# A change to a kernel

A Trainium2 kernel in raw Bass. Each change is traced through the code before it is run; then its result is given, and at the end why.

## The inputs

From the reference program:

~~~python
kernel_name = 'mk_prb_d1_jaxref_r4_e2324d'
_drawn_inputs = setup_inputs
def setup_inputs(seed: int=0):
    np.random.seed(seed)
    _w = jnp.asarray
    def _L0_attn_setup():
        import jax, jax.numpy as jnp
        import numpy as np
        import math
        N_HEADS = 16
        DIM = 256
        B, S = (2, 512)
        def _split_heads(x, n_heads):
            b, s, d = x.shape
            dh = d // n_heads
            return x.reshape(b, s, n_heads, dh).transpose(0, 2, 1, 3)
        key = jax.random.key(seed)
        ks = jax.random.split(key, 9)
        std = 0.02
        inp = {'query': jax.random.normal(ks[0], (B, S, DIM), dtype=jnp.float32), 'mask': jnp.ones((B, S), dtype=jnp.int64), 'q_w': jax.random.normal(ks[1], (DIM, DIM), dtype=jnp.float32) * std, 'q_b': jnp.zeros((DIM,), dtype=jnp.float32), 'k_w': jax.random.normal(ks[2], (DIM, DIM), dtype=jnp.float32) * std, 'k_b': jnp.zeros((DIM,), dtype=jnp.float32), 'v_w': jax.random.normal(ks[3], (DIM, DIM), dtype=jnp.float32) * std, 'v_b': jnp.zeros((DIM,), dtype=jnp.float32), 'out_w': jax.random.normal(ks[4], (DIM, DIM), dtype=jnp.float32) * std, 'out_b': jnp.zeros((DIM,), dtype=jnp.float32)}
        return inp
    _L0_attn_in = _L0_attn_setup()
    def _L0_ffn_setup():
        import jax, jax.numpy as jnp
        import numpy as np
        FP8_MAX = 448.0
        def quant_fp8(x):
            amax = jnp.max(jnp.abs(x)).astype(jnp.float32)
            scale = jnp.minimum(FP8_MAX / jnp.maximum(amax, 1e-12), FP8_MAX)
            x_fp8 = jnp.clip(x * scale, -FP8_MAX, FP8_MAX).astype(jnp.float8_e4m3fn)
            return (x_fp8, 1.0 / scale)
        key = jax.random.key(seed)
        k1, k2, k3 = jax.random.split(key, 3)
        B, S, IN, OUT = (4, 2048, 256, 256)
        input = jax.random.normal(k1, (B, S, IN), dtype=jnp.float32)
        bound = 1.0 / np.sqrt(IN)
        weight = jax.random.uniform(k2, (OUT, IN), dtype=jnp.float32, minval=-bound, maxval=bound)
        bias = jax.random.uniform(k3, (OUT,), dtype=jnp.float32, minval=-bound, maxval=bound)
        return {'input': input, 'weight': weight, 'bias': bias}
    _L0_ffn_in = _L0_ffn_setup()
    _d = {'L0_attn_query': _L0_attn_in['query'], 'L0_attn_mask': _L0_attn_in['mask'], 'L0_attn_q_w': _L0_attn_in['q_w'], 'L0_attn_q_b': _L0_attn_in['q_b'], 'L0_attn_k_w': _L0_attn_in['k_w'], 'L0_attn_k_b': _L0_attn_in['k_b'], 'L0_attn_v_w': _L0_attn_in['v_w'], 'L0_attn_v_b': _L0_attn_in['v_b'], 'L0_attn_out_w': _L0_attn_in['out_w'], 'L0_attn_out_b': _L0_attn_in['out_b'], 'L0_ffn_weight': _L0_ffn_in['weight'], 'L0_ffn_bias': _L0_ffn_in['bias']}
    _x0 = _d['L0_attn_query']
    _d['L0_attn_query'] = jax.random.normal(jax.random.fold_in(jax.random.key(seed), 1), (1, 4096, 256), dtype=_x0.dtype)
    del _x0
    return _d
def setup_inputs(seed=0):
    import zlib
    import numpy as np
    out = dict(_drawn_inputs(seed))
    spreads = {'L0_attn_q_b': (0.0, 0.8),
     'L0_attn_k_b': (0.0, 0.8),
     'L0_attn_v_b': (0.0, 0.316),
     'L0_attn_out_b': (0.0, 0.1)}
    factors = {'L0_attn_q_w': 8.0, 'L0_attn_k_w': 8.0, 'L0_attn_v_w': 8.0}
    for name, (base, spread) in spreads.items():
        noise = np.random.default_rng([zlib.crc32(name.encode()), seed]).standard_normal(out[name].shape)
        drawn = base * np.exp(spread * noise) if base else spread * noise
        out[name] = jnp.asarray(drawn.astype(out[name].dtype))
    for name, factor in factors.items():
        out[name] = (out[name] * factor).astype(out[name].dtype)
    return out
~~~

## The kernel

This version passes the check below. Parts that the changes do not touch are left out, as marked.

~~~python
from contextlib import ExitStack
import concourse.bass as bass
from concourse import mybir
ALU = mybir.AluOpType
ACT = mybir.ActivationFunctionType
AX = mybir.AxisListType
F32 = mybir.dt.float32
BF16 = mybir.dt.bfloat16
F32R = mybir.dt.float32r
I32 = mybir.dt.int32
P = 128
HEADS = 16
EPS = 1e-5
FP8_MAX = 448.0
FP8_MIN_NORMAL = 2.0 ** -6
ROUND_TO_3_BITS = 1.5 * 2.0 ** 20
EXPONENT_BITS = 0x7F800000
PARTS = 2
Q_TERMS = (0, 0, 1)
K_TERMS = (0, 1, 0)
TERMS = len(Q_TERMS)
GROUPS = 2
GROUP = 64
OVERFLOW_MARGIN = 2.0 ** 10
HEADROOM = 16.0
LOG2E = 1.4426950408889634
ONE_BITS = 0x3F800000
MANTISSA_BITS = 0x007FFFFF
EXP_BIAS = 1013270912.0
POLY = (-0.1511656492948532, 12.309608459472656, 23.089841842651367, 37.712982177734375)
LEAD = 3
WIDE = 2
BUFS = 3
RING = 16
VCOLS = 32
def program(nc, x, wq, bq, wk, bk, wv, bv, wo, bo, wf, bf, out):
    _, S, D = x.shape
    DH = D // HEADS
    KD = D // P
    NT = S // P
    CHUNK = 512
    CT = CHUNK // P
    NCH = S // CHUNK
    QB = 4
    UQ = QB * CHUNK
    UNITS = S // UQ
    KT = S // P
    STEPS = UNITS * KT
    UT = UQ // P
    KROWS = TERMS * DH
    STACK = KROWS + PARTS
    UG = UQ // GROUPS
    GT = UG // P
    LOADS = 16 * GROUPS * TERMS
    BLOCKS = P // (PARTS * UT)
    ROW_LOADS = 16 * GROUPS * PARTS * BLOCKS
    D_ROWS = (KT // 2 - 1, KT - 1)
    A_ROWS = [kt for kt in range(KT) if kt not in D_ROWS]
    D_SLOTS = ((2, 4, 6, 14), (16, 24, 26, 34))
    D_SUM = (23, 43)
    HALF = 2 * CHUNK
    MAX_SLOTS = (36, 38)
    UT4 = QB * len(A_ROWS)
    UE = UT4 // WIDE
    HT, HE = UNITS * UT4, UNITS * UE
    AK = CHUNK // UT
    SCALE = float(DH) ** -0.5
    UNIT = LOG2E * 2.0 ** 23
    NH1 = HEADS + 1
    assert (KD, UNITS, DH, KROWS, RING % WIDE, HT % RING, HE % BUFS, UT4 % WIDE) == (2, 2, 16, 48, 0, 0, 0, 0)
    q_dram = nc.dram_tensor("q_parts", [PARTS, NH1 * DH, S], F32, kind="Internal").ap()
    k_dram = nc.dram_tensor("k_parts", [PARTS, NH1 * DH, S], F32, kind="Internal").ap()
    xnT_dram = nc.dram_tensor("xnT_copy", [P, KD, S], F32, kind="Internal").ap()
    with ExitStack() as ctx:
        def sb(name, shape, dt=F32):
            return ctx.enter_context(nc.sbuf_tensor(name, shape, dt))
        def sem(name):
            return ctx.enter_context(nc.semaphore(name))
# ... lines 79 to 81 left out
        v_all = sb("v_all", [P, NT, D])
        d_probs = sb("d_probs", [P, QB * CHUNK])
        w_sb = {n: sb(f"w_{n}", [P, KD, D]) for n in "of"}
        for at, n in enumerate("qkv"):
            w_sb[n] = d_probs[:, at * KD * D:(at + 1) * KD * D].rearrange("p (k n) -> p k n", k=KD)
        qk_bias = sb("qk_bias", [P, 2, KD])
        bv_sb = d_probs[:, 3 * KD * D:].rearrange("p (t d) -> p t d", t=2)
        bo_sb = sb("bo_sb", [P, 2, D])
        bf_sb = sb("bf_sb", [P, 2, D])
# ... lines 91 to 99 left out
        out_scale = sb("out_scale", [P, 1])
        powers = sb("powers", [P, HALF])
        bits = sb("bits", [P, HALF])
        PART_WORDS = PARTS * CHUNK
        parts = {2 + i: t.rearrange("p (a c) -> p a c", a=PARTS) for i, t in enumerate((powers, bits))}
        q_st = sb("q_st", [P, S // GROUPS])
        k_st = sb("k_st", [P, S])
        q_mm, k_mm = q_st.bitcast(F32R), k_st.bitcast(F32R)
        q_top, k_top = (t.bitcast(BF16).rearrange("p (c two) -> p c two", two=2)[:, :, 1] for t in (q_st, k_st))
        v_st = sb("v_st", [P, KT, VCOLS])
        probs = sb("probs", [P, RING * CHUNK])
        xnc = [probs[:, i * CT * D:(i + 1) * CT * D].rearrange("p (t d) -> p t d", t=CT) for i in range(2)]
        xnTc = [probs[:, (2 + i) * CT * D:(3 + i) * CT * D].rearrange("p (k c) -> p k c", k=KD) for i in range(2)]
        xnT_again = [probs[:, i * CT * D:(i + 1) * CT * D].rearrange("p (k c) -> p k c", k=KD) for i in range(4)]
        for at, i in enumerate((4, 5, 0, 1)):
            words = probs[:, 4 * CT * D + at * PART_WORDS:4 * CT * D + (at + 1) * PART_WORDS]
            parts[i] = words.rearrange("p (a c) -> p a c", a=PARTS)
        mcol = sb("mcol", [P, UT])
        mpart = sb("mpart", [P, S // CHUNK])
        neg = sb("neg", [P, PARTS, UT])
        neg_full = sb("neg_full", [P, UT])
        neg_row = sb("neg_row", [P, PARTS * UT])
        o_sb = sb("o_sb", [P, CHUNK])
        o_junk = sb("o_junk", [P, CHUNK])
        o_inf = sb("o_inf", [P, UNITS * HEADS])
        rden = sb("rden", [P, UT])
        all_ok = sb("all_ok", [P, 2])
        flag = sb("flag", [1, 1], I32)
        xq = w_sb["f"][:, :, :].rearrange("p k n -> p (k n)")
        qt = [sb("qt0", [P, CHUNK]), sb("qt1", [P, CHUNK]), o_junk]
        x8T = sb("x8T", [P, KD, S], BF16)
        w8T = sb("w8T", [P, KD, D], BF16)
        cx = xnc[0]
        ctxT = xnTc[0]
        y_sb = [parts[2 + i][:, 0, :].bitcast(BF16)[:, 0:CHUNK] for i in range(2)]
        res = [o_sb, o_junk]
        o_out = [qt[0], qt[1]]
        banks = ctx.enter_context(nc.psum_tensor("banks", [P, 8, CHUNK], F32))
        acc = banks[:, 6, :]
        misc = banks[:, 7, :]
        x_in = [sem("x_in_first"), sem("x_in_rest")]
        q_scaled = sem("q_scaled")
# ... lines 142 to 175 left out
        xq_in = sem("xq_in")
        xq_used = sem("xq_used")
        quant_chain = sem("quant_chain")
        class Pass:
            def __init__(self, tag, full):
                self.full = full
                self.q_in = [sem(f"{tag}_q_in{i}") for i in range(2)]
# ... lines 183 to 186 left out
                self.exp_done = sem(f"{tag}_exp_done")
                self.pv_done = sem(f"{tag}_pv_done")
                self.acc_free = sem(f"{tag}_acc_free")
                self.misc_full = sem(f"{tag}_misc_full")
# ... lines 191 to 194 left out
                self.d_chain = sem(f"{tag}_d_chain")
                self.d_ready = sem(f"{tag}_d_ready")
                self.max_jobs = UT * (S // CHUNK) if full else 1
                self.unit_jobs = QB * len(D_ROWS) + self.max_jobs
                self.head_jobs = UNITS * self.unit_jobs
        first = Pass("a", False)
        second = Pass("b", True)
        LO_0, SAVED_0, V_0 = 4, 16, 4
        EXP_0 = 2 * HE
        PV_0 = STEPS
        ACC_0 = 1
        OUT_0 = 16
        FIRST_MAX = (3, 4)
        TURN_FIRST = 5
        def bank_of(o, par):
            return banks[:, 2 + 2 * par + o, :]
        def buffer_of(o, par, n=None):
            return 2 * (par if n is None else n % 3) + o
        def saved_in_half_1(i, uses):
            return SAVED_0 + (32 * (NCH // 2) if i < 4 else 0) + 16 * uses
        def exp_of(tile):
            return tile // WIDE
        SUM_ORDER = []
        for e in range(UE):
            SUM_ORDER += [(e, i, None, kt) for i, kt in enumerate(A_ROWS) if exp_of(QB * i + QB - 1) == e]
            SUM_ORDER += [(e, None, d, D_ROWS[d]) for d in range(len(D_ROWS)) if D_SUM[d] == e]
        WHOLE = [(i, d) for _, i, d, _ in SUM_ORDER]
        SUM_OF_A = {i: pos for pos, (i, _) in enumerate(WHOLE) if i is not None}
        SUM_OF_D = {d: pos for pos, (_, d) in enumerate(WHOLE) if d is not None}
        def ring_user(tile):
            before, t = divmod(tile - RING, HT)
            u, r = divmod(t, UT4)
            return before * STEPS + u * KT + SUM_OF_A[r // QB]
        tok = "(t p) d -> p t d"
        x_v = x.rearrange("b s d -> (b s) d").rearrange(tok, p=P)
        out_v = out.rearrange("b s d -> (b s) d").rearrange(tok, p=P)
        block = ctx.enter_context(nc.Block())
        @block.sync
        def _(sp):
            wn = {"q": wq, "k": wk, "v": wv, "o": wo, "f": wf}
            def load_w(n):
                sp.dma_start(w_sb[n][:, :, :], wn[n].rearrange("(k p) n -> p k n", p=P)).then_inc(w_in[n], 16)
            def load_x(t0, t1, s):
                sp.dma_start(x_all[:, t0:t1, :], x_v[:, t0:t1, :]).then_inc(s, 16)
# ... lines 239 to 243 left out
            load_w("v")
            for i, b in enumerate((bq, bk)):
                sp.dma_start(qk_bias[:, i, :], b.rearrange("(k p) -> p k", p=P),
                             allow_slow_non_contiguous=True).then_inc(bias_in, 16)
# ... lines 248 to 267 left out
            def save_parts(n, cc, par, half):
                cols = bass.ds(cc * CHUNK + par * UQ, CHUNK)
                for o in range(2):
# ... lines 271 to 276 left out
                    if half == 0:
                        sp.dma_start(dram[HEADS * DH:NH1 * DH], buf[0:DH, :, :]).then_inc(saved, 16)
            def save_chunk(cc, par):
                n = cc * 2 + par
                sp.wait_ge(lo_done, n * 2 + (LO_0 + 1))
                sp.dma_start(xnT_dram[:, :, bass.ds(n * CHUNK, CHUNK)], xnTc[par][:, :, :]
                             ).then_inc(xT_saved[par], 16)
                save_parts(n, cc, par, 0)
# ... lines 285 to 287 left out
            def load_xT(n):
                sp.dma_start(xnT_again[n % 4][:, :, :], xnT_dram[:, :, n * CHUNK:(n + 1) * CHUNK]
                             ).then_inc(xT_back[n % 4], 16)
# ... lines 291 to 311 left out
            def load_k(c, head, half):
                rows, cols = bass.ds(head * DH, DH), slice(half * (S // 2), (half + 1) * (S // 2))
                for i_term, i in enumerate(K_TERMS):
                    for g in range(GROUPS):
                        at = g * GROUP + i_term * DH
                        sp.dma_start(k_st[at:at + DH, cols], k_dram[i, rows, cols]).then_inc(c.k_in[half], 16)
            def load_rows(c, u, count):
                sp.wait_ge(c.row_ready, count)
# ... lines 320 to 326 left out
            def load_first_head(c):
                for u in range(2):
                    load_k(c, 0, u)
                    load_q(c, 0, u)
# ... lines 331 to 345 left out
            for i in range(6):
                sp.wait_ge(parts_saved[i], saved_in_half_1(i, len(range(i // 2, NCH, 3))))
            def attend(c):
                if c.full:
                    load_first_head(c)
                    load_rows(c, 0, 1)
                with sp.Fori(0, HEADS) as h:
                    nxt = sp.snap(h + 1)
                    if not c.full:
                        sp.wait_ge(xq_used, h + 1)
                        half_cols = xnT_dram.rearrange("p k s -> p (k s)")
                        sp.dma_start(xq, half_cols[:, bass.ds(h * CHUNK, CHUNK)]).then_inc(xq_in, 16)
                    load_rows(c, 1, h * 2 + 2)
                    sp.wait_ge(c.st_done, h * HE + UE)
                    load_q(c, nxt, 0)
                    sp.wait_ge(c.st_done, h * HE + (exp_of(UT4 + UT4 // 2 - 1) + 1))
                    load_k(c, nxt, 0)
                    if not c.full:
                        load_rows(c, 0, h * 2 + 3)
                    sp.wait_ge(c.st_done, h * HE + HE)
                    load_k(c, nxt, 1)
                    load_q(c, nxt, 1)
                    if c.full:
                        load_rows(c, 0, h * 2 + 3)
                for u in range(2):
                    sp.wait_ge(c.q_in[u], LOADS * NH1)
                    sp.wait_ge(c.k_in[u], LOADS * NH1)
# ... lines 373 to 386 left out
        def _(pool):
            count = [0]
            def constant(ins):
                count[0] += 1
                ins.then_inc(consts, 1)
                pool.wait_ge(consts, count[0])
# ... lines 393 to 402 left out
            def stage_chunk(n, par):
                pool.tensor_copy(xnc[par][:, :, :], xn_all[:, bass.ds(n * CT, CT), :]).then_inc(xnc_ready, 1)
# ... lines 405 to 412 left out
            RMAX = bass.bass_isa.ReduceOp.max
# ... lines 414 to 416 left out
            def attend(c):
                with pool.Fori(0, HEADS) as h:
                    for half in range(2):
                        pool.wait_ge(c.pv_done, h * STEPS + (PV_0 - STEPS) + KT + (half + 1) * (KT // 2))
                        rows = slice(half * (KT // 2), (half + 1) * (KT // 2))
                        src = v_all.rearrange("p (c u i) d -> p u c i d", u=UNITS, i=CT)[:, half]
                        pool.tensor_copy(v_st[:, rows, 0:DH].rearrange("p (c i) d -> p c i d", i=CT),
                                         src[:, :, :, bass.ds(h * DH, DH)]).then_inc(c.v_in[half], 1)
# ... lines 425 to 431 left out
        def _(act):
            def root(g):
                act.wait_ge(var_ready, g + 1)
                act.activation(ln[:, 1, :], ln[:, 0, :], ACT.Sqrt).then_inc(root_ready, 1)
            def copy_turned(n, par, save_count):
                for k in range(KD):
                    act.wait_ge(turned, n * 2 + (k + 1))
                    if k == 0:
                        act.wait_ge(xT_saved[par], save_count)
                    act.activation(xnTc[par][:, k, :], banks[:, k, :], ACT.Copy).then_inc(xT_ready, 1)
            def high(n, cc, par, o, half):
                i = buffer_of(o, par, n - NCH if half else None)
                act.wait_ge(parts_saved[i], saved_in_half_1(i, (n - NCH) // 3) if half else cc * 32 + SAVED_0)
                act.wait_ge(qk_done, n * 2 + (o + 1))
                act.activation(parts[i][:, 0, :].bitcast(F32R), bank_of(o, par), ACT.Identity,
                               bias=qk_bias[:, o, half:half + 1]).then_inc(hi_done, 1)
# ... lines 448 to 471 left out
            for i in (4, 5, 0, 1):
                act.wait_ge(parts_saved[i], saved_in_half_1(i, len(range(i // 2, NCH, 3))))
            def attend(c):
                def exps(h, e):
                    tile = e * WIDE
                    at = tile % RING * CHUNK
                    act.wait_ge(c.st_done, h * HE + (e + 1))
                    used = max(ring_user(i) for i in range(tile, tile + WIDE))
                    act.wait_ge(c.pv_done, h * STEPS + (PV_0 + used + 1))
                    bank = WIDE * (e % BUFS)
                    act.activation(probs[:, at:at + WIDE * CHUNK].rearrange("p (t c) -> p t c", t=WIDE),
                                   banks[:, bank:bank + WIDE, :], ACT.Exp, scale=1.0 / UNIT).then_inc(c.exp_done, 1)
                if c.full:
                    with act.Fori(0, HEADS) as h:
                        for e in range(HE):
                            exps(h, e)
                else:
                    for h in range(HEADS):
                        for e in range(HE):
                            exps(h, e)
                for e in range(LEAD):
                    exps(HEADS, e)
# ... lines 494 to 496 left out
            with act.If(ok < P):
                attend(second)
                act.wait_ge(second.exp_done, EXP_0 + HEADS * HE + LEAD)
                act.sem_inc(pass2_end, 1)
                act.wait_ge(pass2_end, 3)
            with act.Fori(0, NT // 4) as g:
                act.wait_ge(c_turned, g + 1)
                act.activation(cx[:, :, :], ctx_all[:, bass.ds(g * 4, 4), :], ACT.Copy).then_inc(cx_ready, 1)
                for b in range(2):
                    act.wait_ge(c_turned, g + 2)
                    act.activation(ctxT[:, b, :], banks[:, b, :], ACT.Copy).then_inc(cT_ready, 1)
        @block.vector
        def _(dve):
            links = [0]
            def link(ins):
                links[0] += 1
                ins.then_inc(ln_chain, 1)
                dve.wait_ge(ln_chain, links[0])
            def make_scale(i):
                g, r, s, inv = (fscale[:, i, j:j + 1] for j in range(4))
                link(dve.tensor_scalar(g, amax_all[:, i:i + 1], 1e-12, None, ALU.max))
                link(dve.reciprocal(r, g))
                link(dve.tensor_scalar(s, r, FP8_MAX, FP8_MAX, ALU.mult, ALU.min))
                link(dve.reciprocal(inv, s))
            def quantise(dst, src, s, step):
                y, c, r = (t[:, :] for t in qt)
                step(dve.tensor_scalar(y, src, s, None, ALU.mult))
                step(dve.tensor_scalar(c.bitcast(I32), y.bitcast(I32), EXPONENT_BITS, None, ALU.bitwise_and))
                step(dve.tensor_scalar(c, c, FP8_MIN_NORMAL, ROUND_TO_3_BITS, ALU.max, ALU.mult))
                step(dve.tensor_tensor(r, y, c, ALU.add))
                step(dve.tensor_tensor(y, r, c, ALU.subtract))
                return dve.tensor_scalar(dst, y, FP8_MAX, -FP8_MAX, ALU.min, ALU.max)
            LN_LINKS = 8
            done = [0]
            def ln_step(g, ins):
                done[0] += 1
                ins.then_inc(ln_chain, 1)
                dve.wait_ge(ln_chain, g * LN_LINKS + done[0])
            def row_stats(g):
                done[0] = 0
                for i in range(8):
                    last = dve.bn_stats(stats[:, i, :], x_all[:, bass.ds(g * 8 + i, 1), :].rearrange("p o d -> p (o d)"))
                ln_step(g, last)
            def normalise_rows(g):
                def step(ins):
                    ln_step(g, ins)
# ... lines 543 to 565 left out
            def remainders(n, par, half, outputs=(0, 1)):
                for o in outputs:
                    buf = parts[buffer_of(o, par, n - NCH if half else None)]
                    dve.wait_ge(hi_done, n * 2 + (o + 1))
                    dve.scalar_tensor_tensor(out=buf[:, 1, :].bitcast(F32R), in0=bank_of(o, par),
                                             scalar=qk_bias[:, o, half:half + 1], in1=buf[:, 0, :],
                                             op0=ALU.add, op1=ALU.subtract).then_inc(lo_done, 1)
            def values(n):
                for b in range(2):
                    dve.wait_ge(v_mm, n * 2 + (b + 1))
                    dve.tensor_tensor(v_all[:, bass.ds(n * CT + 2 * b, 2), :],
                                      banks[:, 6 + b, :].rearrange("p (t d) -> p t d", t=2), bv_sb[:, :, :],
                                      ALU.add).then_inc(v_done, 1)
# ... lines 579 to 594 left out
            def largest_of_x(g):
                link(dve.tensor_reduce(amax[:, 0, g:g + 1], xn_all[:, g * 8:(g + 1) * 8, :], AX.XY, ALU.max,
                                       apply_absolute_value=True))
            def largest():
                dve.wait_ge(w_in["f"], 16)
                dve.tensor_reduce(amax[:, 0, 7:8], amax[:, 0, 0:4], AX.X, ALU.max)
                dve.tensor_reduce(amax[:, 1, 7:8], wf_flat, AX.X, ALU.max, apply_absolute_value=True
                                  ).then_inc(amax_ready, 1)
            def quantise_weight():
                dve.wait_ge(lo_done, LO_0 + 4 * NCH)
                quantise(w8T[:, :, :].rearrange("p k n -> p (k n)"), wf_flat, fscale[:, 1, 2:3], link
                         ).then_inc(xq_used, 1)
                dve.wait_ge(xq_used, 1)
            QUANT_STEPS = 6
            D_STEPS = 5
            qn = [0]
            def attend(c):
                MAX_LINKS = 3 + c.full * UT
                SUM_LINKS = 2 if c.full else 3
                HEAD_LINKS = 2 * (MAX_LINKS + SUM_LINKS)
                def chain(ins, count):
                    ins.then_inc(c.chain, 1)
                    dve.wait_ge(c.chain, count)
                def maxima(job0, link0):
                    if c.full:
                        with dve.Fori(0, UT) as i:
                            for kb in range(S // CHUNK):
                                dve.wait_ge(c.misc_full, i * (S // CHUNK) + (job0 + kb + 1))
                                dve.tensor_reduce(mpart[:, kb:kb + 1], misc, AX.X, ALU.max).then_inc(c.misc_free, 1)
                            dve.wait_ge(c.misc_free, i * (S // CHUNK) + (job0 + S // CHUNK))
                            chain(dve.tensor_reduce(mcol[:, bass.ds(i, 1)], mpart[:, :], AX.X, ALU.max),
                                  i + (link0 + 1))
                        link0 = link0 + UT
                    else:
                        some_maxima(job0)
                        dve.wait_ge(c.misc_free, job0 + c.max_jobs)
                    minus_maxima(link0)
                def some_maxima(job):
                    dve.wait_ge(c.misc_full, job + 1)
                    dve.tensor_reduce(mcol[:, :], misc.rearrange("p (t k) -> p t k", t=UT), AX.X, ALU.max
                                      ).then_inc(c.misc_free, 1)
                def minus_maxima(link0):
                    above = 0.0 if c.full else HEADROOM * UNIT
                    chain(dve.tensor_scalar(neg_full[:, :], mcol[:, :], -1.0, -above, ALU.mult, ALU.add), link0 + 1)
                    chain(dve.tensor_copy(neg[:, 0, :].bitcast(F32R), neg_full[:, :]), link0 + 2)
                    chain(dve.tensor_tensor(neg[:, 1, :].bitcast(F32R), neg_full[:, :], neg[:, 0, :], ALU.subtract),
                          link0 + 3)
                    dve.transpose(neg_row[:, :], neg[:, :, :].rearrange("p a t -> p (a t)")).then_inc(c.row_ready, 1)
                def take_sums(h, u, link0):
                    dve.wait_ge(c.pv_done, h * STEPS + (PV_0 + (u + 1) * KT))
                    dve.transpose(o_sb[:, :], acc).then_inc(c.acc_free, 1)
                    dve.wait_ge(c.acc_free, h * 2 + (u + 1 + ACC_0))
                    if not c.full:
                        chain(dve.scalar_tensor_tensor(out=o_junk[:, :], in0=o_sb[:, :], scalar=OVERFLOW_MARGIN,
                                                       in1=zeros[:, :].to_broadcast([P, CHUNK]), op0=ALU.mult,
                                                       op1=ALU.mult, accum_out=o_inf[:, bass.ds(h * 2 + u, 1)]),
                              link0 + 1)
                def d_exponentials(h, u, d, half, job):
                    done = (u * len(D_ROWS) + d) * 2 + half
                    steps = h * (UNITS * len(D_ROWS) * 2 * D_STEPS) + done * D_STEPS
                    words, tops = bits.bitcast(I32), powers.bitcast(I32)
                    result = d_probs[:, half * HALF:(half + 1) * HALF]
                    if d or half:
                        dve.wait_ge(c.d_ready, h * (UNITS * len(D_ROWS) * 2) + done)
                    for i in range(2):
                        dve.wait_ge(c.misc_full, job + (i + 1))
                        dve.tensor_scalar(words[:, i * CHUNK:(i + 1) * CHUNK], misc, -EXP_BIAS, EXP_BIAS,
                                          ALU.max, ALU.add).then_inc(c.misc_free, 1)
                    dve.wait_ge(c.misc_free, job + 2)
                    dve.tensor_scalar(tops[:, :], words[:, :], EXPONENT_BITS, None, ALU.bitwise_and
                                      ).then_inc(c.d_chain, 1)
                    dve.wait_ge(c.d_chain, steps + 1)
                    dve.tensor_scalar(words[:, :], words[:, :], MANTISSA_BITS, ONE_BITS, ALU.bitwise_and,
                                      ALU.bitwise_or).then_inc(c.d_chain, 1)
                    dve.wait_ge(c.d_chain, steps + 2)
                    if d and not half:
                        dve.wait_ge(c.pv_done, h * STEPS + (PV_0 + u * KT + SUM_OF_D[d - 1] + 1))
                    dve.scalar_tensor_tensor(out=result, in0=bits[:, :], scalar=POLY[0], in1=bits[:, :],
                                             op0=ALU.add, op1=ALU.mult).then_inc(c.d_chain, 1)
                    for j in (1, 2):
                        dve.wait_ge(c.d_chain, steps + (2 + j))
                        dve.scalar_tensor_tensor(out=result, in0=result, scalar=POLY[j], in1=bits[:, :],
                                                 op0=ALU.add, op1=ALU.mult).then_inc(c.d_chain, 1)
                    dve.wait_ge(c.d_chain, steps + D_STEPS)
                    dve.scalar_tensor_tensor(out=result, in0=result, scalar=POLY[3], in1=powers[:, :],
                                             op0=ALU.add, op1=ALU.mult).then_inc(c.d_ready, 1)
                def normalise(h, u, link0):
                    sums = o_sb[:, :].rearrange("p (t v) -> p t v", v=VCOLS)
                    chain(dve.reciprocal(rden[:, :], sums[:, :, DH]), link0 + 1)
                    dst = ctx_all.rearrange("p (c u i) d -> p c u i d", u=UNITS, i=CT)
                    for cc in range(NCH // 2):
                        tiles = slice(cc * CT, (cc + 1) * CT)
                        last = dve.tensor_tensor(dst[:, cc, u, :, bass.ds(h * DH, DH)], sums[:, tiles, 0:DH],
                                                 rden[:, tiles].unsqueeze(2).to_broadcast([P, CT, DH]), ALU.mult)
                    last.then_inc(c.chain, 1)
                if not c.full:
                    for n in range(NCH):
                        if n == TURN_FIRST:
                            dve.wait_ge(c.misc_free, c.max_jobs)
                            minus_maxima(0)
                        remainders(NCH + n, n % 2, 1, (0,))
# ... lines 696 to 702 left out
                    make_scale(0)
                    make_scale(1)
                    link(dve.tensor_tensor(out_scale[:, :], fscale[:, 0, 3:4], fscale[:, 1, 3:4], ALU.mult))
                    for i in (2, 3):
                        dve.wait_ge(parts_saved[i], saved_in_half_1(i, len(range(i // 2, NCH, 3))))
                    quantise_weight()
                else:
                    maxima(0, 0)
                JOB0 = c.max_jobs
                with dve.Fori(0, HEADS) as h:
                    job = h * c.head_jobs + JOB0
                    lk = h * HEAD_LINKS + MAX_LINKS
                    for d in range(len(D_ROWS)):
                        for half in range(2):
                            d_exponentials(h, 0, d, half, job + (QB * d + 2 * half))
                    maxima(job + QB * len(D_ROWS), lk)
                    take_sums(h, 0, lk + MAX_LINKS)
                    normalise(h, 0, lk + (MAX_LINKS + SUM_LINKS - 2))
                    job = job + c.unit_jobs
                    for d in range(len(D_ROWS)):
                        for half in range(2):
                            d_exponentials(h, 1, d, half, job + (QB * d + 2 * half))
                    lk = lk + (MAX_LINKS + SUM_LINKS)
                    maxima(job + QB * len(D_ROWS), lk)
                    if not c.full:
                        dve.wait_ge(xq_in, h * 16 + 16)
                        qn[0] = 0
                        def qstep(ins):
                            qn[0] += 1
                            ins.then_inc(quant_chain, 1)
                            dve.wait_ge(quant_chain, h * QUANT_STEPS + qn[0])
                        quantise(x8T[:, :, :].rearrange("p k s -> p (k s)")[:, bass.ds(h * CHUNK, CHUNK)], xq,
                                 fscale[:, 0, 2:3], qstep).then_inc(xq_used, 1)
                        two = x_all[:, bass.ds(h * 2, 2), :]
                        qstep(dve.tensor_tensor(two, two, bo_sb[:, :, :], ALU.add))
                    take_sums(h, 1, lk + MAX_LINKS)
                    normalise(h, 1, lk + (MAX_LINKS + SUM_LINKS - 2))
                dve.wait_ge(c.chain, HEADS * HEAD_LINKS + MAX_LINKS)
            attend(first)
            link(dve.tensor_reduce(all_ok[:, 0:1], o_inf[:, :], AX.X, ALU.add))
            dve.tensor_scalar(all_ok[:, 1:2], all_ok[:, 0:1], 0.0, None, ALU.is_equal).then_inc(flag_ok, 1)
            dve.wait_ge(flag_sum, 1)
            dve.tensor_copy(flag[0:1, 0:1], misc[0:1, 0:1]).then_inc(flag_ready, 1)
            dve.wait_ge(flag_ready, 1)
            ok = dve.value_load(flag[0:1, 0:1], min_val=0, max_val=P)
            with dve.If(ok < P):
                attend(second)
                dve.wait_ge(second.misc_free, HEADS * second.head_jobs + second.max_jobs)
                dve.sem_inc(pass2_end, 1)
                dve.wait_ge(pass2_end, 3)
            with dve.Fori(0, NT // 4) as g:
                for b in range(2):
                    dve.wait_ge(out_ready, g * 2 + (b + 1))
                    dve.wait_ge(ffn_done, g * 2 + (b + 1))
                    dve.scalar_tensor_tensor(out=y_sb[b], in0=banks[:, 4 + b, :], scalar=out_scale[:, 0:1],
                                             in1=bf_sb[:, :, :].rearrange("p t d -> p (t d)"), op0=ALU.mult,
                                             op1=ALU.add).then_inc(y_done, 1)
# ... lines 760 to 769 left out
        def _(pe):
# ... lines 771 to 773 left out
            def turn(n, par):
                pe.wait_ge(xnc_ready, n)
                turn_tiles(xnc[par])
            def turn_tiles(src):
                for k in range(KD):
                    for j in range(CT):
                        last = pe.transpose(banks[:, k, j * P:(j + 1) * P], src[:, j, k * P:(k + 1) * P],
                                            ident[:, :])
                    last.then_inc(turned, 1)
            def chunk_columns(xT, o):
                return xT.rearrange("f (i j p) -> f j i p", i=CT, j=QB) if o == 0 else xT
            def project(n, par, half, xT, outputs=(0, 1)):
                for o in outputs:
                    pe.wait_ge(lo_done, n * 2 + (LO_0 - 4 + o + 1))
                    for k in range(KD):
                        last = pe.matmul(bank_of(o, par),
                                         w_sb["qk"[o]][:, k, half * P:(half + 1) * P],
                                         chunk_columns(xT[:, k, :], o), start=(k == 0), stop=(k == KD - 1))
                    last.then_inc(qk_done, 1)
# ... lines 793 to 816 left out
            def attend(c):
                def misc_job(job, ready):
                    if ready:
                        pe.wait_ge(c.misc_free, job)
                def max_part(u, g, job, count, ready=True):
                    if g == 0:
                        misc_job(job, ready)
                    else:
                        pe.wait_ge(c.max_half, count)
                    rows = slice(g * GROUP, g * GROUP + KROWS)
                    for t in range(GT):
                        at, to = u * UG + t * P, (g * GT + t) * AK
                        last = pe.matmul(misc[:, to:to + AK], q_top[rows, at:at + P], k_top[rows, 0:AK],
                                         start=True, stop=True)
                    last.then_inc(c.misc_full if g == GROUPS - 1 else c.max_half, 1)
                def all_max_jobs(u, job0, loads, first_unit=False):
                    for s in (c.q_in[u], *c.k_in):
                        pe.wait_ge(s, loads)
                    for i in range(UT):
                        g, t = divmod(i, GT)
                        rows, at = slice(g * GROUP, g * GROUP + KROWS), u * UG + t * P
                        for kb in range(S // CHUNK):
                            if i or kb or not first_unit:
                                pe.wait_ge(c.misc_free, job0 + (i * (S // CHUNK) + kb))
                            pe.matmul(misc, q_mm[rows, at:at + P], k_mm[rows, kb * CHUNK:(kb + 1) * CHUNK],
                                      start=True, stop=True).then_inc(c.misc_full, 1)
                def scores(h, e, before_unit=None):
                    nxt, e = divmod(e, HE)
                    u, r0 = e // UE, e % UE * WIDE
                    if r0 == 0:
                        if before_unit:
                            before_unit(u, nxt)
                        pe.wait_ge(c.row_in[u], h * ROW_LOADS + ROW_LOADS * (1 + nxt))
                        pe.wait_ge(c.q_in[u], h * LOADS + LOADS * (1 + nxt))
                    pe.wait_ge(c.exp_done, h * HE + (EXP_0 + nxt * HE + e - BUFS + 1))
                    for r in range(r0, r0 + WIDE):
                        i, qb = divmod(r, QB)
                        if u == 0 and r % (UT4 // 2) == 0:
                            pe.wait_ge(c.k_in[r // (UT4 // 2)], h * LOADS + LOADS * (1 + nxt))
                        last = score_tile(banks[:, WIDE * (e % BUFS) + r - r0, :], A_ROWS[i], u, qb)
                    last.then_inc(c.st_done, 1)
                def score_tile(out, kt, u, qb):
                    blocks = q_mm[:, u * UG:(u + 1) * UG].rearrange("k (c j x) -> k j c x", j=QB // GROUPS, x=P)
                    rows = slice(qb % GROUPS * GROUP, qb % GROUPS * GROUP + STACK)
                    return pe.matmul(out, k_mm[rows, kt * P:(kt + 1) * P], blocks[rows, qb // GROUPS],
                                     start=True, stop=True)
                def d_scores(h, u, d, qb, job):
                    pe.wait_ge(c.misc_free, job)
                    if u == 0 and qb == 0:
                        pe.wait_ge(c.k_in[D_ROWS[d] // (KT // 2)], h * LOADS + LOADS)
                    score_tile(misc, D_ROWS[d], u, qb).then_inc(c.misc_full, 1)
                def weighted_sum(h, u, n):
                    e, i, d, kt = SUM_ORDER[n]
                    first_one, last_one = n == 0, n == len(SUM_ORDER) - 1
                    if first_one:
                        pe.wait_ge(c.acc_free, h * 2 + (u + ACC_0))
                    if u == 0 and kt in (0, KT // 2):
                        pe.wait_ge(c.v_in[kt // (KT // 2)], h + 1)
                    if d is None:
                        pe.wait_ge(c.exp_done, h * HE + (EXP_0 + u * UE + exp_of(QB * i + QB - 1) + 1))
                        for qb in range(QB):
                            at = (u * UT4 + QB * i + qb) % RING * CHUNK
                            last = pe.matmul(banks[VCOLS * qb:VCOLS * (qb + 1), 6, :], v_st[:, kt, :],
                                             probs[:, at:at + CHUNK], start=first_one, stop=last_one,
                                             tile_position=(0, VCOLS * qb))
                    else:
                        pe.wait_ge(c.d_ready, h * (UNITS * len(D_ROWS) * 2) + (u * len(D_ROWS) + d + 1) * 2)
                        for qb in range(QB):
                            last = pe.matmul(banks[VCOLS * qb:VCOLS * (qb + 1), 6, :], v_st[:, kt, :],
                                             d_probs[:, qb * CHUNK:(qb + 1) * CHUNK], start=False,
                                             stop=False, tile_position=(0, VCOLS * qb))
                    last.then_inc(c.pv_done, 1)
                if c.full:
                    all_max_jobs(0, 0, LOADS, True)
                else:
                    for n in range(NCH):
                        pe.wait_ge(xT_back[n % 4], 16 * (n // 4 + 1))
                        project(NCH + n, n % 2, 1, xnT_again[n % 4], (0,))
                        project(NCH + n, n % 2, 1, xnT_again[n % 4], (1,))
                        if n in FIRST_MAX:
                            g = FIRST_MAX.index(n)
                            if g == 0:
                                pe.wait_ge(c.q_in[0], LOADS)
                                pe.wait_ge(c.k_in[0], LOADS)
                                pe.wait_ge(v_done, V_0 + 2 * NCH)
                            max_part(0, g, 0, 1, ready=False)
                JOB0 = c.max_jobs
                for e in range(LEAD):
                    if e in (1, 2) and not c.full:
                        pe.wait_ge(lo_done, LO_0 + 4 * NCH - 2 * (2 - e))
                    scores(0, e)
                with pe.Fori(0, HEADS) as h:
                    D_JOBS = QB * len(D_ROWS)
                    job_of = [h * c.head_jobs + (JOB0 + u * c.unit_jobs) for u in range(UNITS)]
                    jobs = {}
                    for u in range(UNITS):
                        for d, slots in enumerate(D_SLOTS):
                            for qb, e in enumerate(slots):
                                jobs[u * UE + e] = (
                                    lambda u=u, d=d, qb=qb: d_scores(h, u, d, qb, job_of[u] + (QB * d + qb)))
                        if not c.full:
                            for g, e in enumerate(MAX_SLOTS):
                                jobs[u * UE + e] = lambda u=u, g=g: max_part(1 - u, g, job_of[u] + D_JOBS, h * 2 + (2 + u))
                    def maximum_first(u, nxt):
                        j0 = job_of[1 - u] + D_JOBS
                        all_max_jobs(u, j0, h * LOADS + LOADS * (1 + nxt))
                    for e in range(HE):
                        scores(h, e + LEAD, maximum_first if c.full else None)
                        u = e // UE
                        if not c.full and e % UE == MAX_SLOTS[0]:
                            pe.wait_ge(c.q_in[1 - u], h * LOADS + LOADS * (1 + u))
                            pe.wait_ge(c.k_in[0], h * LOADS + LOADS * (1 + u))
                        if e in jobs:
                            jobs[e]()
                        for n, entry in enumerate(SUM_ORDER):
                            if entry[0] == e % UE:
                                weighted_sum(h, u, n)
                pe.wait_ge(c.exp_done, EXP_0 + HEADS * HE + LEAD)
            attend(first)
            pe.wait_ge(first.misc_free, HEADS * first.head_jobs + first.max_jobs)
            pe.wait_ge(flag_ok, 1)
            pe.matmul(misc[0:1, 0:1], all_ok[:, 1:2], ones[:, :], start=True, stop=True).then_inc(flag_sum, 1)
            pe.wait_ge(flag_ready, 1)
            ok = pe.value_load(flag[0:1, 0:1], min_val=0, max_val=P)
            with pe.If(ok < P):
                attend(second)
                pe.wait_ge(second.misc_free, HEADS * second.head_jobs + second.max_jobs)
                pe.sem_inc(pass2_end, 1)
                pe.wait_ge(pass2_end, 3)
            pe.wait_ge(w_in["o"], 16)
            with pe.Fori(0, NT // 4) as g:
                pe.wait_ge(cx_ready, g + 1)
                for b in range(2):
                    for j in range(2):
                        for k in range(KD):
                            last = pe.transpose(banks[:, b, (2 * k + j) * P:(2 * k + j + 1) * P],
                                                cx[:, 2 * b + j, k * P:(k + 1) * P], ident[:, :])
                last.then_inc(c_turned, 1)
                for b in range(2):
                    pe.wait_ge(y_done, g * 2 + (b + 1))
                    for j in range(2):
                        for k in range(KD):
                            last = pe.matmul(banks[:, 4 + b, j * D:(j + 1) * D],
                                             x8T[:, k, bass.ds(g * (4 * P) + (2 * b + j) * P, P)], w8T[:, k, :],
                                             start=(k == 0), stop=(k == KD - 1))
# ... lines 962 to 971 left out
_INS = ["L0_attn_query", "L0_attn_q_w", "L0_attn_q_b", "L0_attn_k_w", "L0_attn_k_b", "L0_attn_v_w", "L0_attn_v_b",
        "L0_attn_out_w", "L0_attn_out_b", "L0_ffn_weight", "L0_ffn_bias"]
def kernel(**inputs):
# ... lines 975 to 980 left out
    for name in _INS:
# ... lines 982 to 986 left out
        args.append(nc.dram_tensor(f"in_{name}_dram", a.shape, _mybir.dt.from_np(a.dtype), kind="ExternalInput").ap())
    shape = inputs["L0_attn_query"].shape
    args.append(nc.dram_tensor("out_0_dram", shape, _mybir.dt.float32, kind="ExternalOutput").ap())
# ... lines 990 to 993 left out
~~~

## The check

Each version is built for the chip and then run in the instruction-level simulator with its race detector on. The run must end, and the outputs must be finite and agree with the reference within bounds. A version can fail by a data race, a semaphore race, a deadlock, NaN or inf, wrong values, a read of memory that it has not written, or a refusal by the build. The simulator fills memory that was never written with NaN and refuses most reads of bytes that still belong to an earlier tile.

## Change 1, to the kernel above

~~~diff
--- before.py
+++ after.py
@@ -56,10 +56,12 @@
     ROW_LOADS = 16 * GROUPS * PARTS * BLOCKS
     D_ROWS = (KT // 2 - 1, KT - 1)
     A_ROWS = [kt for kt in range(KT) if kt not in D_ROWS]
-    D_SLOTS = ((2, 4, 6, 14), (16, 24, 26, 34))
-    D_SUM = (23, 43)
+    D_SLOTS = ((2, 4, 6, 14), (16, 24, 38, 40))
+    D_PIECES = 4
+    D_SUM = ((23, 25, 27, 29), (49, 51, 53, 55))
     HALF = 2 * CHUNK
-    MAX_SLOTS = (36, 38)
+    MAX_SLOTS = (34, 36)
+    BEFORE_MAX = 3 * QB // 2
     UT4 = QB * len(A_ROWS)
     UE = UT4 // WIDE
     HT, HE = UNITS * UT4, UNITS * UE
@@ -126,7 +128,8 @@
         all_ok = sb("all_ok", [P, 2])
         flag = sb("flag", [1, 1], I32)
         xq = w_sb["f"][:, :, :].rearrange("p k n -> p (k n)")
-        qt = [sb("qt0", [P, CHUNK]), sb("qt1", [P, CHUNK]), o_junk]
+        horner = sb("horner", [P, HALF])
+        qt = [horner[:, 0:CHUNK], horner[:, CHUNK:HALF], o_junk]
         x8T = sb("x8T", [P, KD, S], BF16)
         w8T = sb("w8T", [P, KD, D], BF16)
         cx = xnc[0]
@@ -216,11 +219,14 @@
             return tile // WIDE
         SUM_ORDER = []
         for e in range(UE):
-            SUM_ORDER += [(e, i, None, kt) for i, kt in enumerate(A_ROWS) if exp_of(QB * i + QB - 1) == e]
-            SUM_ORDER += [(e, None, d, D_ROWS[d]) for d in range(len(D_ROWS)) if D_SUM[d] == e]
-        WHOLE = [(i, d) for _, i, d, _ in SUM_ORDER]
+            SUM_ORDER += [(e, i, None, None, kt) for i, kt in enumerate(A_ROWS) if exp_of(QB * i + QB - 1) == e]
+            SUM_ORDER += [(e, None, d, piece, D_ROWS[d]) for d in range(len(D_ROWS)) for piece in range(D_PIECES)
+                          if D_SUM[d][piece] == e]
+        WHOLE = [(i, d) for _, i, d, piece, _ in SUM_ORDER if piece in (None, D_PIECES - 1)]
         SUM_OF_A = {i: pos for pos, (i, _) in enumerate(WHOLE) if i is not None}
         SUM_OF_D = {d: pos for pos, (_, d) in enumerate(WHOLE) if d is not None}
+        def d_job(c, n):
+            return n if c.full or n < BEFORE_MAX else n + c.max_jobs
         def ring_user(tile):
             before, t = divmod(tile - RING, HT)
             u, r = divmod(t, UT4)
@@ -667,16 +673,16 @@
                     dve.tensor_scalar(words[:, :], words[:, :], MANTISSA_BITS, ONE_BITS, ALU.bitwise_and,
                                       ALU.bitwise_or).then_inc(c.d_chain, 1)
                     dve.wait_ge(c.d_chain, steps + 2)
-                    if d and not half:
-                        dve.wait_ge(c.pv_done, h * STEPS + (PV_0 + u * KT + SUM_OF_D[d - 1] + 1))
-                    dve.scalar_tensor_tensor(out=result, in0=bits[:, :], scalar=POLY[0], in1=bits[:, :],
+                    dve.scalar_tensor_tensor(out=horner[:, :], in0=bits[:, :], scalar=POLY[0], in1=bits[:, :],
                                              op0=ALU.add, op1=ALU.mult).then_inc(c.d_chain, 1)
                     for j in (1, 2):
                         dve.wait_ge(c.d_chain, steps + (2 + j))
-                        dve.scalar_tensor_tensor(out=result, in0=result, scalar=POLY[j], in1=bits[:, :],
+                        dve.scalar_tensor_tensor(out=horner[:, :], in0=horner[:, :], scalar=POLY[j], in1=bits[:, :],
                                                  op0=ALU.add, op1=ALU.mult).then_inc(c.d_chain, 1)
                     dve.wait_ge(c.d_chain, steps + D_STEPS)
-                    dve.scalar_tensor_tensor(out=result, in0=result, scalar=POLY[3], in1=powers[:, :],
+                    if d and not half:
+                        dve.wait_ge(c.pv_done, h * STEPS + (PV_0 + u * KT + SUM_OF_D[d - 1] + 1))
+                    dve.scalar_tensor_tensor(out=result, in0=horner[:, :], scalar=POLY[3], in1=powers[:, :],
                                              op0=ALU.add, op1=ALU.mult).then_inc(c.d_ready, 1)
                 def normalise(h, u, link0):
                     sums = o_sb[:, :].rearrange("p (t v) -> p t v", v=VCOLS)
@@ -712,20 +718,29 @@
                 with dve.Fori(0, HEADS) as h:
                     job = h * c.head_jobs + JOB0
                     lk = h * HEAD_LINKS + MAX_LINKS
-                    for d in range(len(D_ROWS)):
-                        for half in range(2):
-                            d_exponentials(h, 0, d, half, job + (QB * d + 2 * half))
-                    maxima(job + QB * len(D_ROWS), lk)
+                    d_exponentials(h, 0, 0, 0, job + d_job(c, 0))
+                    d_exponentials(h, 0, 0, 1, job + d_job(c, 2))
+                    d_exponentials(h, 0, 1, 0, job + d_job(c, 4))
+                    if not c.full:
+                        maxima(job + BEFORE_MAX, lk)
+                    d_exponentials(h, 0, 1, 1, job + d_job(c, 6))
+                    if c.full:
+                        maxima(job + QB * len(D_ROWS), lk)
                     take_sums(h, 0, lk + MAX_LINKS)
                     normalise(h, 0, lk + (MAX_LINKS + SUM_LINKS - 2))
                     job = job + c.unit_jobs
-                    for d in range(len(D_ROWS)):
-                        for half in range(2):
-                            d_exponentials(h, 1, d, half, job + (QB * d + 2 * half))
                     lk = lk + (MAX_LINKS + SUM_LINKS)
-                    maxima(job + QB * len(D_ROWS), lk)
+                    d_exponentials(h, 1, 0, 0, job + d_job(c, 0))
+                    d_exponentials(h, 1, 0, 1, job + d_job(c, 2))
+                    d_exponentials(h, 1, 1, 0, job + d_job(c, 4))
+                    if not c.full:
+                        maxima(job + BEFORE_MAX, lk)
+                    d_exponentials(h, 1, 1, 1, job + d_job(c, 6))
+                    if c.full:
+                        maxima(job + QB * len(D_ROWS), lk)
                     if not c.full:
                         dve.wait_ge(xq_in, h * 16 + 16)
+                        dve.wait_ge(c.d_ready, (h + 1) * (UNITS * len(D_ROWS) * 2))
                         qn[0] = 0
                         def qstep(ins):
                             qn[0] += 1
@@ -866,7 +881,7 @@
                         pe.wait_ge(c.k_in[D_ROWS[d] // (KT // 2)], h * LOADS + LOADS)
                     score_tile(misc, D_ROWS[d], u, qb).then_inc(c.misc_full, 1)
                 def weighted_sum(h, u, n):
-                    e, i, d, kt = SUM_ORDER[n]
+                    e, i, d, piece, kt = SUM_ORDER[n]
                     first_one, last_one = n == 0, n == len(SUM_ORDER) - 1
                     if first_one:
                         pe.wait_ge(c.acc_free, h * 2 + (u + ACC_0))
@@ -880,12 +895,14 @@
                                              probs[:, at:at + CHUNK], start=first_one, stop=last_one,
                                              tile_position=(0, VCOLS * qb))
                     else:
+                        cols = slice(piece * (CHUNK // D_PIECES), (piece + 1) * (CHUNK // D_PIECES))
                         pe.wait_ge(c.d_ready, h * (UNITS * len(D_ROWS) * 2) + (u * len(D_ROWS) + d + 1) * 2)
                         for qb in range(QB):
-                            last = pe.matmul(banks[VCOLS * qb:VCOLS * (qb + 1), 6, :], v_st[:, kt, :],
-                                             d_probs[:, qb * CHUNK:(qb + 1) * CHUNK], start=False,
+                            last = pe.matmul(banks[VCOLS * qb:VCOLS * (qb + 1), 6, cols], v_st[:, kt, :],
+                                             d_probs[:, qb * CHUNK:(qb + 1) * CHUNK][:, cols], start=False,
                                              stop=False, tile_position=(0, VCOLS * qb))
-                    last.then_inc(c.pv_done, 1)
+                    if piece in (None, D_PIECES - 1):
+                        last.then_inc(c.pv_done, 1)
                 if c.full:
                     all_max_jobs(0, 0, LOADS, True)
                 else:
@@ -905,20 +922,19 @@
                     if e in (1, 2) and not c.full:
                         pe.wait_ge(lo_done, LO_0 + 4 * NCH - 2 * (2 - e))
                     scores(0, e)
-                with pe.Fori(0, HEADS) as h:
-                    D_JOBS = QB * len(D_ROWS)
+                def one_head(h):
                     job_of = [h * c.head_jobs + (JOB0 + u * c.unit_jobs) for u in range(UNITS)]
                     jobs = {}
                     for u in range(UNITS):
                         for d, slots in enumerate(D_SLOTS):
                             for qb, e in enumerate(slots):
                                 jobs[u * UE + e] = (
-                                    lambda u=u, d=d, qb=qb: d_scores(h, u, d, qb, job_of[u] + (QB * d + qb)))
+                                    lambda u=u, d=d, qb=qb: d_scores(h, u, d, qb, job_of[u] + d_job(c, QB * d + qb)))
                         if not c.full:
                             for g, e in enumerate(MAX_SLOTS):
-                                jobs[u * UE + e] = lambda u=u, g=g: max_part(1 - u, g, job_of[u] + D_JOBS, h * 2 + (2 + u))
+                                jobs[u * UE + e] = lambda u=u, g=g: max_part(1 - u, g, job_of[u] + BEFORE_MAX, h * 2 + (2 + u))
                     def maximum_first(u, nxt):
-                        j0 = job_of[1 - u] + D_JOBS
+                        j0 = job_of[1 - u] + QB * len(D_ROWS)
                         all_max_jobs(u, j0, h * LOADS + LOADS * (1 + nxt))
                     for e in range(HE):
                         scores(h, e + LEAD, maximum_first if c.full else None)
@@ -931,6 +947,12 @@
                         for n, entry in enumerate(SUM_ORDER):
                             if entry[0] == e % UE:
                                 weighted_sum(h, u, n)
+                if c.full:
+                    with pe.Fori(0, HEADS) as h:
+                        one_head(h)
+                else:
+                    for h in range(HEADS):
+                        one_head(h)
                 pe.wait_ge(c.exp_done, EXP_0 + HEADS * HE + LEAD)
             attend(first)
             pe.wait_ge(first.misc_free, HEADS * first.head_jobs + first.max_jobs)
~~~

### Trace

1. Hunks in order.
   - Constants: `D_SLOTS` row 1 becomes (16, 24, 38, 40), `D_SUM` becomes four pieces per row, `MAX_SLOTS` becomes (34, 36), and `BEFORE_MAX` = 6.
   - SBUF: `horner` [P, 1024] replaces qt0 and qt1.
   - `SUM_ORDER` gains `piece`, and `d_job` is new.
   - `d_exponentials` works in `horner`, and its `pv_done` wait moves to before the last step.
   - The DVE head loop puts `maxima` between (d=1, half 0) and (d=1, half 1) in the first pass, and adds a `d_ready` wait before `quantise`.
   - `weighted_sum` does D rows in 128-column pieces of bank 6.
   - `one_head` is unrolled over heads in the first pass. The job indices of `misc` (bank 7) change.

2. Sizes: KT=32, A_ROWS has 30 rows (15 and 31 left out), UT4=120, UE=60, HE=120, STEPS=64, and first.unit_jobs = 8+1 = 9. The slots 2, 4, 6, 14, 16, 24, 34, 36, 38, 40 are distinct, so no entry in `jobs` overwrites another.

3. Do the two sides of bank 7 agree on job numbers? First pass, base J:
   - PE: n=0..5 wait `misc_free` J..J+5. `max_part` g=0 at slot 34 waits J+6, and g=1 waits `max_half` and increments `misc_full`. n=6, 7 give J+7, J+8.
   - DVE: halves at J, J+2, J+4, then `maxima(job + BEFORE_MAX)` waits `misc_full` J+7 and `misc_free` J+7. The last half, at `d_job(c, 6)` = J+7, waits `misc_full` J+8 and J+9.
   - The total is 9, equal to `unit_jobs`.
   - Full pass: `d_job` is n, D jobs are 0..7, and the maxima start at J+8 on both sides. Slot 40 precedes `maximum_first` at slot 57.

   Every overwrite of bank 7 waits for the read before it.

4. Positions in `WHOLE`. Row i is summed at e = 2i+1. D0 pieces follow rows 11, 12, 13, 14 (e=23..29), so its counted piece is position 15. D1 pieces at 49..55 follow rows 24..27, which gives 28 + 1 = position 29. Row 29 at e=59 is last with position 31, so `pv_done` still rises by 32 per unit. `first_one` is row 0 and `last_one` is row 29, both full width.

5. Does a partial count let a reader in early? `ring_user` uses the new `SUM_OF_A`; row 15 is position 16, after D0. The pool rewrites v_st half 0 after 16 sums of unit 1: rows 0..14 and D0, exactly kt 0..15. The uncounted pieces precede the counted one on PE, and the Trainium skill's TensorE page states that matmuls complete in program order. Half 1 waits for all 64. D1 pieces read v_st row 31 after the `v_in[1]` wait at kt=16 (e=31).

6. Accumulation of pieces. Row 0 with `start=True` covers all 512 columns in each 32-partition quadrant. A piece writes columns 0:128, 128:256, 256:384 or 384:512 with `start=False`, so it adds where the bit is set. For these matmuls the PSUM page's rule on clearing bits concerns only `first_mm`, which no piece carries. Each d_probs slice is [P, 128] and each output [32, 128] in one bank, so shapes agree. Every column of D0 and D1 is added once.

7. Could DVE and PE wait on each other? DVE (d=1, half 0) frees jobs 4 and 5 first, then its last step waits `pv_done` for position 15, issued at slot 29.
   - From slot 24 to 29 PE waits for d_ready 2, which needs jobs 0..3 only (slots 2..14).
   - At 34 PE needs `misc_free` J+6, already given.
   - At 38 it needs J+7, given by `some_maxima` after slot 36.
   - D1 at slot 49 needs d_ready 4, which needs jobs at slots 38 and 40.
   - ACT exp e needs the sum of row (2e-15)//4, issued about seven slots earlier.

   In unit 1, slot 34 waits for next-head `q_in[0]` and `k_in[0]`. SP loads these after `st_done` UE and 90, reached at slots 56 and 86, while this wait is at slot 94. SP's earlier `load_rows(c, 1, ...)` needs row_ready 2h+2, produced after slot 36 of unit 0. No cycle appears.

8. Is data reloaded under the later D scores? Unit 0's last D score is slot 40; `load_q(nxt, 0)` needs `st_done` UE at slot 56. Unit 1's last D score is slot 100; K half 1 and Q unit 1 reload after `st_done` HE at slot 116. K half 0 reloads after slot 86, and D0 in unit 1 ended at slot 74. The scores at 98 and 100 read kt=31, in half 1. Row loads following the earlier maxima target the other unit's columns. `neg_row` is rewritten only after job 6 of the unit, issued after PE passed the `row_in` wait for the previous contents.

9. d_probs reuse. The last step for d=1 half 0 waits for D0's counted piece; half 1 follows it in the same queue. For d=0 of the next unit, `take_sums` has waited for all 32 sums. The swap leaves both waits in front of the only d_probs write.

10. horner. Steps: POLY[0] after steps+2, j=1 after +3, j=2 after +4, last after +5. The next half writes `horner` only after the d_ready wait. When d=half=0 that wait is skipped; `take_sums` closes it, since D1's sum itself waited for d_ready. Before `quantise`, d_ready must be (h+1)*8, which is 8 per head.

11. After `quantise`, its last operation reads y = horner[:, 0:512] and signals only `xq_used`. Could the next head's POLY[0] overtake it? The following `qstep(...tensor_tensor(two...))` runs behind it and its completion is awaited at h*6+6. The Trainium skill's TensorE page gives VectorE a strict FIFO queue, and the DVE page has each operation drain before the next. Further, the PE and DVE waits of `take_sums` lie between. For the weights, `dve.wait_ge(xq_used, 1)` closes it.

12. Remaining places. `c.chain` order is unchanged: maxima, take_sums, normalise. `horner` is 4096 bytes per partition, equal to qt0 plus qt1. `o_out` becomes two slices; its tail users are left out, and printed `quantise` takes `t[:, :]` and bitcasts as before. In the unrolled loop h is a plain integer, and the lambdas run inside `one_head`. `max_half` counts 2h+2+u are still in sequence.

13. Weighing. No fault was found. The riskiest new access is the reuse of `horner` by both the D exponentials and `quantise`, closed by `dve.wait_ge(c.d_ready, (h + 1) * (UNITS * len(D_ROWS) * 2))` and by the awaited `qstep` after it. The uncounted pieces are closed by the counted last one. The forecast is a pass, with the unseen `o_out` users as the remaining doubt.

Verdict before the run: it passes the check (chance of passing: 87 in 100).

### Result

The version passed the check. It also gave the right result on a Trainium2 chip.

## Why change 1 passed

A near version failed with a data race:

~~~text
RaceCondition: Single-core race (core 0)
WRITE(horner) without proper synchronization with prior op READ(horner) which is DVE instruction #267, but this WRITE is only synchronized with DVE instructions through #266.
[cut]
~~~

From that version to this one:

~~~diff
--- before.py
+++ after.py
@@ -741,4 +741,5 @@
                     if not c.full:
                         dve.wait_ge(xq_in, h * 16 + 16)
+                        dve.wait_ge(c.d_ready, (h + 1) * (UNITS * len(D_ROWS) * 2))
                         qn[0] = 0
                         def qstep(ins):
~~~

The change puts two users on one buffer. `qt` becomes `[horner[:, 0:CHUNK], horner[:, CHUNK:HALF], o_junk]`, and `d_exponentials` now runs its polynomial in `horner`. In the first pass `maxima` moved ahead of `d_exponentials(h, 1, 1, 1, ...)`, so that call's last step, which reads `in0=horner[:, :]`, comes directly before `quantise`. The first operation of `quantise` writes y, which is `horner[:, 0:512]`. Before the change, qt0 and qt1 were separate tensors and no such pair existed.

The line `dve.wait_ge(c.d_ready, (h + 1) * (UNITS * len(D_ROWS) * 2))` waits for 8 increments per head. The eighth comes from that last read. The near version lacks only this line. Its message reports a WRITE of horner synchronised through #266 while READ #267 is open. The likely pair is the first write of `quantise` and that last polynomial step; the instructions are not named. The existing `dve.wait_ge(xq_in, ...)` covers a load and does not cover this read.

The deciding rule comes from the message: the checker wants proper synchronization, such as a completed semaphore, between two DVE accesses of the same bytes when one of them is a write. The Trainium skill's VectorE page likewise warns, for a read after a write, that the DRAIN does not replace a semaphore. Whether the near version harms a chip was not run.

The trace in hindsight. The forecast was right. Step 10 decided it: it found the sharing of `horner` between the polynomial and `quantise`, and closed it with the `d_ready` wait at (h+1)*8, which recounts as 2*2*2 per head. Step 13 named the same line. Step 11 adds the per-operation drain as support; the completion wait at h*6+6 is what carries that step. Step 12 left the tail users of `o_out` open because their lines are left out. The pass settles that doubt for the checker, and the right result on the chip agrees.

To carry over. When scratch buffers of two routines on one engine are merged and the work between them is moved away, check that before the later routine's first write there is an explicit drain or a wait that covers the earlier routine's last read, such as one on the semaphore raised by that read or by a later compute instruction of the engine (here the awaited `qstep`), and recount that value per loop trip.
